# A change to a kernel

A Trainium2 kernel in raw Bass. Each change is traced through the code before it is run; then its result is given, and at the end why.

## The inputs

The reference program's inputs, by name, type and shape:

~~~text
x: float32 [32, 64, 512]
ctx_1024: float32 [32, 64, 128]
mask_SxS2_ff0: float32 [64, 64]
L0_attn_Wq_d: float32 [512, 12]
L0_attn_bq_d: float32 [12]
L0_attn_W_qk: float32 [12, 128]
L0_attn_b_qk: float32 [128]
L0_attn_Wkv_d: float32 [512, 4]
L0_attn_bkv_d: float32 [4]
L0_attn_Wv_u: float32 [4, 512]
L0_attn_bv_u: float32 [512]
L0_attn_Wo: float32 [512, 512]
L0_attn_bo: float32 [512]
L0_ffn_W_up: float32 [512, 512]
L0_ffn_gate_w: float32 [4, 512]
L0_ffn_expert_bias: float32 [4]
L0_ffn_lora_A: float32 [4, 8, 512]
L0_ffn_lora_B: float32 [4, 512, 8]
L1_attn_up_w: float32 [128, 512]
L1_attn_gate_w: float32 [128, 512]
L1_attn_local_point: float32 [128]
L1_attn_local_approx_output: float32 [512, 128]
L1_attn_fuse_weight: float32 [512, 128, 6]
L1_attn_discount_factor: float32 [6]
L1_attn_ffn_gate_w: float32 [1248, 512]
L1_attn_ffn_up_w: float32 [1248, 512]
L1_attn_ffn_down_w: float32 [512, 1248]
L1_xattn_Wq: float32 [64, 64]
L1_xattn_Wk: float32 [64, 64]
L1_xattn_Wv: float32 [64, 64]
L1_xattn_Wskip: float32 [64, 64]
L1_ffn_gate_w: float32 [512, 8]
L1_ffn_up_w: float32 [512, 1024]
L1_ffn_down_w: float32 [1024, 512]
L1_ffn_fc1_w: float32 [512, 256]
L1_ffn_fc2_w: float32 [256, 512]
L1_ffn_expert_w: float32 [256, 256]
L1_ffn_ln_gamma: float32 [512]
L1_ffn_ln_beta: float32 [512]
~~~

## The kernel

This version passes the check below. Parts that the changes do not touch are left out, as marked.

~~~python
import math
from contextlib import ExitStack
import concourse.bass as bass
from concourse import mybir
F32 = mybir.dt.float32
F16 = mybir.dt.float16
BF16 = mybir.dt.bfloat16
ALU = mybir.AluOpType
ACT = mybir.ActivationFunctionType
AX = mybir.AxisListType
NSEQ, S, D = 32, 64, 512
TOK = NSEQ * S
NT = TOK // 128
KB = D // 128
NC = 4
TC = NT // NC
CH = 128 * TC
EPS = 1e-5
H = 32
# ... lines 20 to 24 left out
WS = 2.0 ** 8
# ... lines 26 to 64 left out
def wait_apart(eng, sem, value, marks):
    eng.wait_ge(sem, value)
    eng.sem_inc(marks, 1)
# ... lines 68 to 72 left out
        last = nc.tensor.transpose(ps[:, 128 * k:128 * k + 128], xn[:, 128 * k:128 * k + 128], held.ident[:])
# ... lines 74 to 110 left out
def update_tile(v, nc, held, c, i, ready, x_sum, scale, read, marks, credit=1):
# ... lines 112 to 116 left out
def stats_tile(v, nc, held, c, i, read, read_at, marks):
    apart, stats = marks
# ... lines 119 to 128 left out
def soft_unit(nc, v, sems, bufs, u, slot, credit=0):
    s_ready, top_ready, t_ready, sub_ready = sems
    p_s, top, prob = bufs
    scores = p_s[:, 2 * slot:2 * slot + 2, :].rearrange("p b (h k) -> p (b h) k", k=S)
# ... lines 133 to 142 left out
def transpose_unit(nc, pe, held, sems, p_t, prob, u, slot):
    exp_ready, pt_ready, t_ready = sems
# ... lines 145 to 152 left out
def high_pt(nc, act, sems, pt, p_t, u, slot, credit=0):
    t_ready, v_ready, pt_high = sems
# ... lines 155 to 164 left out
def stage_a(nc, held, a):
    with ExitStack() as es:
        def sb(name, shape, dt=F32):
            return es.enter_context(nc.sbuf_tensor("a_" + name, shape, dt))
        def sem(name):
            held.used_up.append(nc.alloc_semaphore("a_" + name))
            return held.used_up[-1]
        def pb(name, shape):
            return es.enter_context(nc.psum_tensor("a_" + name, shape, F32))
# ... lines 174 to 176 left out
        bd = held.bd
# ... lines 178 to 186 left out
        pt = [sb("pt_high", [128, 3, 2, D], F16), sb("pt_low", [128, 3, 2, D], F16)]
# ... lines 188 to 193 left out
        wv_bd = spare[:, 4 * D:4 * D + 512].rearrange("p (o h d) -> p o h d", o=4, h=H)
        bv_rep = spare[:, 4 * D + 512:4 * D + 1024].rearrange("p (o n) -> p o n", o=4)
        sel_wv = spare[:, 4 * D + 1024:4 * D + 1152].rearrange("p (o h) -> p o h", o=4)
        bvo = spare[0:2, 4 * D + 1536:5 * D + 1536]
# ... lines 198 to 213 left out
        p_st = pb("p_st", [128, 2, D])
        p_v = pb("p_v", [128, D])
        p_m = pb("p_m", [128, D])
        p_f = pb("p_f", [128, 2, D])
        vb_clear, xn_ready, tr_ready, xt_ready, lat_ready, kf_ready, kh_ready, keys_ready, bd_ready, vt_ready, \
# ... lines 219 to 221 left out
            fold_ready, wvo_read, y_high, y_low, growth_ready, growth_exp, delta_ready, par_v, masks_ready, next_clear, kt_in, cd_in, next_high, next_ks, next_low, next_vb, par_a, par_b, par_c = (sem(n) for n in (
# ... lines 223 to 234 left out
        last = {4: ("Y", NC - 1, 0), 6: ("P", NC - 1, 0), 7: ("Y", NC - 1, 1)}
# ... lines 236 to 238 left out
        after = {N: [("P", NC - 1, 1), ("Y", NC - 1, 2)], N + 1: [("P", NC - 1, 2)]}
# ... lines 240 to 254 left out
        held.rs_steps = 4 * NC - 2
# ... lines 256 to 259 left out
        with nc.Block() as block:
            @block.sync
            def _(sp):
# ... lines 263 to 267 left out
                def spread(c):
                    sp.wait_ge(keys_ready, c + 1)
                    sp.wait_ge(bd_clear, 2)
                    if c >= 2:
                        sp.wait_ge(st_ready, 2 * TC * (c - 1))
                    for h in range(2, 8):
                        for r in range(3):
                            p = slice(32 * r + DL * h, 32 * r + DL * h + DL)
                            fetch(bd[p, c % 2, :, h, :], keys[p, :].rearrange("p (b k) -> p b k", k=S), bd_in)
# ... lines 277 to 308 left out
            def _(pool):
# ... lines 310 to 358 left out
                def rstd_next(c):
                    tiles = slice(TC * c, TC * c + TC)
                    pool.wait_ge(stats, TC * (c + 1))
                    nc.gpsimd.tensor_scalar(held.ve[:, tiles], held.mv[:, tiles, 1], EPS, None,
                                            ALU.add).then_inc(held.rs_ready, 1)
                    pool.wait_ge(held.rs_ready, 2 * NC + 2 * c + 1)
                    nc.gpsimd.tensor_tensor(held.rstd[:, tiles, 0], held.ve[:, tiles], held.mhalf[:, tiles],
                                            ALU.pow).then_inc(held.rs_ready, 1)
# ... lines 367 to 422 left out
            def _(v):
                made = 0
# ... lines 425 to 428 left out
                def stats_x(c):
                    v.wait_ge(x_in[c], 16)
                    for i in range(TC):
                        nc.vector.bn_stats(xst[:, i, :], held.X[:, TC * c + i, :]).then_inc(x_stats, 1)
# ... lines 433 to 436 left out
                def norm(c, i):
                    v.wait_ge(held.rs_ready, 2 * c + 2)
                    if TC * c + i >= 2:
                        v.wait_ge(tr_ready, TC * c + i - 1)
                    norm_tile(nc, held, xn[:, i % 2, :], TC * c + i).then_inc(xn_ready, 1)
# ... lines 442 to 451 left out
                def spread(c, heads):
                    v.wait_ge(keys_ready, c + 1)
                    v.wait_ge(bd_clear, 1 + c % 2)
                    if c >= 2:
                        v.wait_ge(st_ready, 2 * TC * (c - 1))
                    for h in heads:
                        nc.vector.tensor_scalar(bd[0:PR, c % 2, :, h, :], keys[0:PR, :].rearrange("p (b k) -> p b k", k=S),
                                                held.mask_a[:, h:h + 1], None, ALU.mult).then_inc(bd_ready, 1)
                def values(c):
                    v.wait_ge(vt_ready, c + 1)
                    v.wait_ge(vb_clear, 4)
                    if c >= 2:
                        v.wait_ge(v_ready, 2 * TC * (c - 1))
# ... lines 465 to 468 left out
                    for h in range(2):
                        r = slice(64 * h, 64 * h + 64)
                        v.wait_ge(vb_high, 2 * c + h + 1)
                        nc.vector.tensor_tensor(vb[1][r, c % 2, :, h, 0:DL], vt[r], vb[0][r, c % 2, :, h, 0:DL],
                                                ALU.subtract).then_inc(vb_ready, 1)
# ... lines 474 to 476 left out
                    nc.vector.scalar_tensor_tensor(qs[r, c % 2, g, :], bank(("Q", c, g))[r], 1.0 / WS,
                                                   qs[r, c % 2, g, :], ALU.mult, ALU.subtract).then_inc(q_low, 1)
                def peak(n):
                    v.wait_ge(s_ready, n + 1)
                    if n >= 2:
                        v.wait_ge(m_ready, n - 1)
                    nc.vector.tensor_reduce(top[:, n % 2, :], p_s[:].rearrange("p b (h k) -> p (b h) k", k=S),
                                            AX.X, ALU.max).then_inc(top_ready, 1)
                def norm_z(t):
                    c, i = t // TC, t % TC
                    sums = p_v[:, 0:2 * UH * (DL + 1)].rearrange("p (s h n) -> p s h n", s=2, n=DL + 1)
                    v.wait_ge(v_ready, 2 * t + 2)
                    nc.vector.reciprocal(rec[:], sums[:, :, :, DL]).then_inc(rec_ready, 1)
                    if c:
                        v.wait_ge(zt_ready, c)
                    v.wait_ge(rec_ready, t + 1)
                    nc.vector.tensor_tensor(z[:, i, :, :, :], sums[:, :, :, 0:DL],
                                            rec[:].rearrange("p s (h a) -> p s h a", a=1)
                                            .broadcast_to([128, 2, UH, DL]), ALU.mult).then_inc(z_ready, 1)
# ... lines 496 to 499 left out
                def update(c, i):
                    t = TC * c + i
                    v.wait_ge(o_ready, t + 1)
                    nc.vector.scalar_tensor_tensor(held.X[:, t, :], bank(("P" if c == NC - 1 else "O", c, i)), 1.0 / (AS * WS),
                                                   held.X[:, t, :], ALU.mult, ALU.add).then_inc(x_read, 1)
                def measure(c, i):
                    t = TC * c + i
                    v.wait_ge(x_read, t + 1)
                    nc.vector.bn_stats(held.st[:, i, :], held.X[:, t, :]).then_inc(bn_ready, 1)
                    v.wait_ge(bn_ready, t + 1)
                    nc.vector.bn_aggr(held.mv[:, t, :], held.st[:, i, :]).then_inc(stats, 1)
# ... lines 511 to 520 left out
                def latent_weights():
# ... lines 522 to 529 left out
                    nc.vector.tensor_scalar(held.kq_bias[:], kq_raw, held.ident[:, 96 + 2 * QL:97 + 2 * QL], AS,
                                            ALU.add, ALU.mult).then_inc(wkq_ready, 1)
                def query_weights():
                    qr = slice(96, 97 + 2 * QL)
                    step(nc.vector.tensor_scalar(wqk_s[qr, :, :], wqk_raw[qr, :, :], WS, None, ALU.mult))
                    v.wait_ge(cast, made)
# ... lines 536 to 541 left out
                    v.wait_ge(cast, made)
# ... lines 543 to 546 left out
                def spread_wv():
                    v.wait_ge(par_v, 32)
                    v.wait_ge(pat, 13)
                    for o in range(4):
                        nc.vector.tensor_tensor(
                            wv_bd[:, o, :, :], wv_t[:, o:o + 1, :].broadcast_to([128, H, DL]),
                            sel_wv[:, o, :].rearrange("p (h a) -> p h a", a=1).broadcast_to([128, H, DL]),
                            ALU.mult).then_inc(wv_ready, 1)
                def spread_bv():
                    for o in range(4):
# ... lines 557 to 572 stand in the diff
                                                   ALU.mult, ALU.subtract).then_inc(wvo_read, 1)
                def make_onehot():
                    v.wait_ge(par_c, 160)
                    v.wait_ge(pat, 17)
                    step(nc.vector.tensor_reduce(held.mask_b[:], sel_b, AX.X, ALU.add))
                    step(nc.vector.tensor_reduce(mask_top, mask4, AX.X, ALU.max))
                    for m in (0, 64):
                        step(nc.vector.tensor_tensor(held.onehot[:, m:m + 64], held.ident[:, 0:64], held.ident[:, 64:128],
                                                     ALU.add))
                    v.wait_ge(cast, made)
                    nc.vector.tensor_scalar(held.mask_bs[:], held.mask_b[:], AS, None, ALU.mult).then_inc(masks_ready, 1)
                    step(nc.vector.tensor_scalar(mask4, mask4, mask_top, DH ** 0.5 * XS * AS, ALU.subtract, ALU.mult))
                def make_masks():
                    v.wait_ge(cast, made)
                    step(nc.vector.tensor_copy(held.mk01[:], mask4))
                    v.wait_ge(cast, made)
                    step(nc.vector.tensor_tensor(mask_rest, mask4, held.mk01[:], ALU.subtract))
                    v.wait_ge(cast, made)
                    step(nc.vector.tensor_copy(held.mk01[64:128, :], mask_rest[64:128, :]))
                    step(nc.vector.tensor_copy(held.mk2[:], mask_rest))
                    v.wait_ge(cast, made)
# ... lines 594 to 619 left out
                        low_y(0)
                def after_peak(c, j):
# ... lines 622 to 630 stand in the diff
                            make_masks()
                        if j == 5:
                            make_rest()
                    if j == (6 if c == 0 else 1) and c + 2 < NC:
                        norm(c + 2, 0)
                        norm(c + 2, 1)
                    if j == 7 and c + 2 < NC:
                        norm(c + 2, 2)
                        norm(c + 2, 3)
# ... lines 640 to 647 left out
                    if more and 3 <= j < 5:
                        spread(c + 1, range(j - 3, j - 2))
# ... lines 650 to 653 left out
                nc.vector.memset(bd[0:96, 0, :, :, :], 0.0).then_inc(bd_clear, 1)
                v.wait_ge(pat, 9)
                step(nc.vector.tensor_reduce(held.mask_a[:], sel_a, AX.X, ALU.add))
                step(nc.vector.tensor_reduce(sel_q, held.ident[:, 96 + QL:96 + 2 * QL], AX.X, ALU.add))
                step(nc.vector.tensor_reduce(held.sel_low[:], held.ident[:, 32:64], AX.X, ALU.add))
                nc.vector.tensor_copy(held.ident16[:], held.ident[:]).then_inc(id_ready, 1)
# ... lines 660 to 665 stand in the diff
                spread_wv()
                for i in range(TC):
                    norm(0, i)
# ... lines 669 to 687 stand in the diff
                    if n + 1 < N:
                        peak(n + 1)
# ... lines 690 to 704 left out
                v.wait_ge(stats, NT)
            @block.scalar
            def _(act):
# ... lines 708 to 722 left out
                def high_query(c, g):
# ... lines 724 to 726 left out
                    nc.scalar.activation(qs[0:PR, c % 2, g, :], bank(("Q", c, g))[0:PR], ACT.Copy,
                                         scale=1.0 / WS).then_inc(q_high, 1)
# ... lines 729 to 759 left out
                def expo(n):
                    act.wait_ge(st_ready, n + 1)
                    if n >= 2:
                        act.wait_ge(pt_ready, n - 1)
                    nc.scalar.activation(ex[:, n % 2, :, :], p_st[:], ACT.Exp,
                                         scale=DL ** -0.5 / (AS * AS)).then_inc(exp_ready, 1)
                def high_p(n):
                    act.wait_ge(exp_ready, n + 1)
                    if n >= 3:
                        act.wait_ge(v_ready, n - 2)
                    nc.scalar.activation(pt[0][:, n % 3, :, :], ex[:, n % 2, :, :], ACT.Copy).then_inc(pt_high, 1)
# ... lines 771 to 775 left out
                def high_weights(q):
                    part = slice(PC * q, PC * q + PC)
                    act.wait_ge(wc_in, 16)
                    nc.scalar.activation(held.wc_hi[:, part], raw[:, q, :], ACT.Copy, scale=WS).then_inc(wc_high, 1)
# ... lines 780 to 822 left out
            def _(pe):
                def claim(use):
# ... lines 825 to 831 left out
                    if kind == "V":
                        pe.wait_ge(vb_ready, 2 * c + 2)
# ... lines 834 to 867 left out
                        last = nc.tensor.matmul(bank(("Q", c, g))[0:PR],
                                                w[0:KQ, g, :, :].rearrange("p a n -> p (a n)"), keys[0:KQ, :],
                                                start=w is held.wqk[0], stop=w is held.wqk[1])
                    last.then_inc(q_ready, 1)
                def turn_z(c):
                    pe.wait_ge(z_ready, TC * c + TC)
# ... lines 874 to 882 left out
                def output(c, i):
                    pe.wait_ge(zt_low, c + 1)
                    pe.wait_ge(wvo_read, 4)
# ... lines 886 to 896 left out
                def turn_y(i):
                    pe.wait_ge(z_ready, TC * (NC - 1) + i + 1)
# ... lines 899 to 903 left out
                                                    held.ident[r, r], start=True, stop=True)
                    last.then_inc(zt_ready, 1)
# ... lines 906 to 912 stand in the diff
                def fold_bvo(os):
                    pe.wait_ge(wv_ready, 8)
                    for o in os:
                        nc.tensor.matmul(p_st[:, 1, :], bv_rep[:, o, :], wo[:, o, :], start=o == 0, stop=False)
                    if 3 in os:
                        nc.tensor.matmul(p_st[:, 1, :], held.ones[0:1, :], bo, start=False, stop=True).then_inc(fold_ready, 1)
                def front(use):
                    kind, c, i = use
                    claim(use)
# ... lines 922 to 937 left out
                def scores(n):
                    c, i, slot = n // 8, n % 8 // 2, n % 2
                    if c:
                        pe.wait_ge(bd_in, 288 * c)
                    pe.wait_ge(bd_ready, 8 + 2 * c)
                    pe.wait_ge(q_low, 4 * c + 2 * slot + 2)
                    if n:
                        pe.wait_ge(top_ready, n)
                    for gi in range(2):
                        for s in range(2):
                            at = 128 * i + 64 * s
                            last = nc.tensor.matmul(p_s[64 * s:64 * s + 64, gi, :],
                                                    qs[0:PR, c % 2, 2 * slot + gi, at:at + 64],
                                                    bd[0:PR, c % 2, 2 * i + s, :, :].rearrange("p h k -> p (h k)"),
                                                    start=True, stop=True)
                    last.then_inc(s_ready, 1)
# ... lines 954 to 961 left out
                def keep_warm(times):
                    for _ in range(times):
                        nc.tensor.matmul(p_m[0:96, :], held.ident16[:, 0:96],
                                         held.ident16[:].rearrange("p (a n) -> p a n", a=1).broadcast_to([128, 4, 128]),
                                         start=True, stop=True)
                def scores_t(n):
                    c, i, slot = n // 8, n % 8 // 2, n % 2
# ... lines 969 to 975 stand in the diff
                        at = 128 * i + 64 * s
                        for hp in range(4):
                            last = nc.tensor.matmul(p_st[:, s, 128 * hp:128 * hp + 128],
                                                    bd[:, c % 2, 2 * i + s, 2 * hp:2 * hp + 2, :]
# ... lines 980 to 982 left out
                    last.then_inc(st_ready, 1)
                def attend(n):
# ... lines 985 to 990 stand in the diff
                        for hp in range(4):
                            at = (DL + 1) * (UH * s + 8 * slot + 2 * hp)
                            last = mm3(nc, p_v[:, at:at + 2 * (DL + 1)],
# ... lines 994 to 996 left out
                    last.then_inc(v_ready, 1)
                pe.wait_ge(id_ready, 1)
                keep_warm(EARLY_WARM)
# ... lines 1000 to 1018 stand in the diff
                    if n == 7:
                        keep_warm(6)
                    if n + 1 < N:
                        scores(n + 1)
                    if n in TAIL:
                        keep_warm(TAIL[n])
                    if n >= 2:
# ... lines 1026 to 1031 stand in the diff
                            keep_warm(3)
                        for use in chunk_uses(n // 8, n % 8):
                            front(use)
                        keep_warm(WAITS.get(n, light(n // 8, n % 8)))
                    else:
                        for use in after[n]:
                            if use == ("P", NC - 1, 2):
                                keep_warm(5)
                            front(use)
# ... lines 1041 to 1048 left out
def part_b(nc, held, a, es):
    p = Part()
    if True:
        def sb(name, shape, dt=F32):
            return es.enter_context(nc.sbuf_tensor("b_" + name, shape, dt))
        def sem(name):
            return held.sems.enter_context(nc.semaphore("b_" + name))
# ... lines 1056 to 1058 left out
        kt, bd, ks, cd, vb = held.b_kt, held.b_bd, held.b_ks, held.b_cd, held.b_vb
        top = sb("top", [128, 2, UH], BF16)
        prob = held.wf_hi[:, 0:8 * D].bitcast(F32).rearrange("p (b h k) -> p b h k", b=2, h=UH)
        pt = [w[:, 8 * D:12 * D].rearrange("p (b q n) -> p b q n", b=2, q=2) for w in (held.wf_hi, held.wf_lo)]
        rec = sb("rec", [128, 2, UH])
        o = held.wf_lo[:, 0:4 * D].bitcast(F32).rearrange("p (b k q h d) -> p b k q h d", b=2, k=KB, q=4, h=2)
# ... lines 1065 to 1074 stand in the diff
        VW = 8
        ctx_b = a["ctx"].rearrange("(b k) n -> k b n", k=S)
        rs_at = held.rs_steps = held.rs_steps + 2
        held.rs_c = rs_at
        held.rs_steps += 2 * NC
        held.b_done = v_ready, VW + N
        held.b_outputs = z_ready, N
        if True:
            def sync(sp):
                def fetch(c, i):
# ... lines 1085 to 1094 left out
                    sp.wait_ge(vb_ready, VB * t + VB)
# ... lines 1096 to 1103 left out
            def gpsimd(pool):
                late = slice(NT - TC, NT)
                nc.gpsimd.tensor_scalar(held.ve[:, late], held.mv[:, late, 1], EPS, None, ALU.add).then_inc(held.rs_ready, 1)
# ... lines 1107 to 1110 left out
                nc.gpsimd.tensor_tensor(held.nmr[:], held.mv[:, :, 0], held.rstd[:, :, 0], ALU.mult).then_inc(nm_ready, 1)
                pool.wait_ge(nm_ready, 1)
                nc.gpsimd.tensor_scalar(held.nmr[:], held.nmr[:], -1.0, None, ALU.mult).then_inc(nm_ready, 1)
                pool.sem_inc(vb_ready, 3 * VB)
                pool.sem_inc(bd_ready, 5)
                def tile(c, i, fresh):
                    t, b = TC * c + i, i % 2
                    for h in range(2):
                        wait_apart(pool, vb_ready if h == 0 else bd_ready, VB * t + 2 * VB if h == 0 else 2 * t + 4,
                                   held.apart)
                        wait_apart(pool, ks_ready, 2 * t + h + 1, held.apart)
                        wait_apart(pool, bd_high, 2 * t + h + 1, held.apart)
# ... lines 1123 to 1126 left out
                    made = VB * t + 2 * VB
                    if fresh:
                        wait_apart(pool, cd_in[b], 32 * (TC // 2 * c + i // 2), held.apart)
                    wait_apart(pool, bd_ready, 2 * t + 5, held.apart)
                    nc.gpsimd.tensor_scalar(cd[:, b, :, :], cd[:, b, :, :], AS, None, ALU.mult).then_inc(vb_ready, 1)
                    wait_apart(pool, vb_ready, made + 1, held.apart)
                    wait_apart(pool, v_ready, 2 * t + 2, held.apart)
                    halves = [(slice(64 * h, 64 * h + 64), h) for h in range(2)]
                    part = slice(2 * i, 2 * i + 2)
                    for r, h in halves:
                        nc.gpsimd.tensor_copy(vb[0][r, part, :, h, 0:DH],
                                              cd[r, b, :, :].rearrange("p b (g d) -> p b g d", g=G8)
                                              ).then_inc(vb_ready, 1)
                    for r, h in halves:
                        wait_apart(pool, vb_ready, made + 2 + h, held.apart)
# ... lines 1142 to 1147 stand in the diff
                def rstd_next(c):
                    tiles = slice(TC * c, TC * c + TC)
                    pool.wait_ge(stats, TC * c + TC)
                    pool.wait_ge(vb_ready, VB * (min(TC * c + 2 * TC, NT) + 2))
                    rstd_steps(nc, pool, held, tiles, held.rs_c + 2 * c)
                    pool.wait_ge(held.rs_ready, held.rs_c + 2 * c + 2)
                    nc.gpsimd.tensor_tensor(held.nmr[:, tiles], held.mv[:, tiles, 0], held.rstd[:, tiles, 0],
                                            ALU.mult).then_inc(held.nmr_ready, 1)
                    pool.wait_ge(held.nmr_ready, 2 * c + 1)
                    nc.gpsimd.tensor_scalar(held.nmr[:, tiles], held.nmr[:, tiles], -1.0, None,
                                            ALU.mult).then_inc(held.nmr_ready, 1)
# ... lines 1159 to 1165 stand in the diff
                    norm_tile(nc, held, xn[:, t % 2, :], t).then_inc(xn_ready, 1)
                def low_x(t):
# ... lines 1168 to 1171 left out
                def peak(n):
                    slot = n % 2
                    v.wait_ge(s_ready, n + 1)
                    if n >= 2:
                        v.wait_ge(sub_ready, n - 1)
                    nc.vector.tensor_reduce(top[:, slot, :],
                                            p_s[:, 2 * slot:2 * slot + 2, :].rearrange("p b (h k) -> p (b h) k", k=S),
# ... lines 1179 to 1184 stand in the diff
                    v.wait_ge(v_ready, VW + n + 1)
# ... lines 1186 to 1191 stand in the diff
                        rec[:, slot, :].rearrange("p (k q a) -> p k q a", k=KB, a=1).broadcast_to([128, KB, 4, DH]),
                        ALU.mult).then_inc(z_ready, 1)
                def add(t):
# ... lines 1195 to 1203 stand in the diff
                norm(0)
                norm(1)
                low_x(0)
                low_x(1)
                for n in range(-2, N + 2):
                    if n >= N - 2:
                        norm_o(n - 2)
                    if 0 <= n < N:
# ... lines 1212 to 1218 stand in the diff
                        p.c.low(v, 1)
                    if n == N - 1:
                        p.c.gate(v, 0)
                    if n + 2 < N:
# ... lines 1223 to 1230 stand in the diff
                    act.wait_ge(nm_ready, 2)
                    act.wait_ge(tr_ready, t - 1)
                    nc.scalar.activation(xn[:, t % 2, :], held.X[:, t, :], ACT.Identity, bias=held.nmr[:, t:t + 1],
                                         scale=held.rstd[:, t, 0:1]).then_inc(xn_ready, 1)
# ... lines 1235 to 1262 left out
                def high_p(n):
                    if n >= 2:
                        act.wait_ge(v_ready, VW + n - 1)
                    for b in range(2):
                        act.wait_ge(t_ready, 2 * n + b + 1)
                        nc.scalar.activation(pt[0][:, n % 2, b, :], p_t[:, b, :], ACT.Copy, scale=PS).then_inc(pt_high, 1)
# ... lines 1269 to 1296 left out
            def tensor(pe):
                pe.sem_inc(v_ready, VW)
# ... lines 1299 to 1303 left out
                def scores(n):
                    slot, t = n % 2, n // 2
                    pe.wait_ge(xt_ready, t + 1)
                    pe.wait_ge(bd_ready, 2 * t + 5)
                    if n >= 2:
                        pe.wait_ge(exp_ready, n - 1)
                    banks = (2 * slot, 2 * slot + 1)
                    for r in banks:
                        nc.tensor.matmul(p_s[:, r, :], held.onehot[:],
                                         held.mk01[:].rearrange("p (a k) -> p a k", a=1).broadcast_to([128, 8, S]),
                                         start=True, stop=False)
                    for q, r in enumerate(banks):
                        half = slice(64 * q, 64 * q + 64)
                        nc.tensor.matmul(p_s[:, r, :], held.onehot[half, :],
                                         held.mk2[half, :].rearrange("p (a k) -> p a k", a=1).broadcast_to([64, 8, S]),
                                         start=False, stop=False)
                    for k in range(KB):
                        for term, (x, w) in enumerate(((xt[0], bd[0]), (xt[0], bd[1]), (xt[1], bd[0]))):
                            for s in range(2):
                                seq = slice(128 * (t % TC) + 64 * s, 128 * (t % TC) + 64 * s + 64)
                                for r in banks:
                                    pair = slice(32 * r, 32 * r + 32)
                                    last = nc.tensor.matmul(p_s[64 * s:64 * s + 64, r, 128 * k:128 * k + 128],
                                                            x[pair, k, seq], w[pair, :, k, seq],
                                                            start=False, stop=k == KB - 1 and term == 2)
                    last.then_inc(s_ready, 1)
# ... lines 1330 to 1338 left out
                def turn_p(n):
                    pe.wait_ge(exp_ready, n + 1)
                    for q in range(2):
                        if n:
                            pe.wait_ge(pt_ready, 2 * n + q - 1)
# ... lines 1344 to 1348 left out
                def attend(n):
                    slot, t = n % 2, n // 2
                    pe.wait_ge(pt_ready, 2 * n + 2)
                    pe.wait_ge(vb_ready, VB * t + 3 * VB)
                    if n:
                        pe.wait_ge(z_ready, n)
# ... lines 1355 to 1363 left out
                def keep_warm(times):
                    for _ in range(times):
                        nc.tensor.matmul(p_v, held.ident16[:],
                                         held.ident16[:].rearrange("p (a n) -> p a n", a=1).broadcast_to([128, 4, 128]),
                                         start=True, stop=True)
# ... lines 1369 to 1393 left out
def part_c(nc, held, a, es):
    def sb(name, shape, dt=F32):
        return es.enter_context(nc.sbuf_tensor("c_" + name, shape, dt))
    def sem(name):
        return held.sems.enter_context(nc.semaphore("c_" + name))
# ... lines 1399 to 1412 left out
    xn_ready, t_ready, hi_ready, xt_ready, aux_ready, gated, zp_ready, zt_ready, zh_ready, zl_ready, zc_ready, ident_ready, lora_hi, \
        lora_lo, out_ready, updated, stats = (sem(n) for n in (
# ... lines 1415 to 1419 left out
    held.rs_d = held.rs_steps - 2 * NC
    p = Part()
    p.stats, p.updated, p.zp_ready, p.xt_ready = stats, updated, zp_ready, xt_ready
# ... lines 1423 to 1463 left out
    def measure(v, t):
        stats_tile(v, nc, held, t // TC, t % TC, updated, t + 1, (held.apart, stats))
# ... lines 1466 to 1490 left out
    def norm(act, t):
        act.wait_ge(held.nmr_ready, 2 * (t // TC) + 2)
        if t >= 2:
            act.wait_ge(t_ready, t - 1)
        nc.scalar.activation(xn[:, t % 2, :], held.X[:, t, :], ACT.Identity, bias=held.nmr[:, t:t + 1],
                             scale=held.rstd[:, t, 0:1]).then_inc(xn_ready, 1)
# ... lines 1497 to 1591 left out
    p.low, p.norm, p.trans, p.high, p.aux, p.main, p.gate = low, norm, trans, high, aux, main, gate
    p.gpsimd, p.vector, p.scalar, p.tensor = gpsimd, vector, scalar, tensor
    return p
def part_d(nc, held, a, es, c_part):
    if True:
        def sb(name, shape, dt=F32):
            return es.enter_context(nc.sbuf_tensor(name, shape, dt))
        def sem(name):
            return held.sems.enter_context(nc.semaphore("d_" + name))
# ... lines 1601 to 1605 left out
        xn_ready, t_ready, hi_ready, xt_ready, up_ready, terms_in, sg_ready, keep_ready, val_ready, \
            hh_ready, h_ready, down_done, y_ready, y_read, stats = (sem(n) for n in (
# ... lines 1608 to 1622 left out
        if True:
# ... lines 1624 to 1667 left out
            def vector(v):
# ... lines 1669 to 1678 left out
                def norm(c, i):
                    if i == 0:
                        v.wait_ge(held.rs_ready, held.rs_e)
                    v.wait_ge(t_ready, TC * c + i + 1)
                    norm_tile(nc, held, xn[:, i % 2, :], TC * c + i).then_inc(xn_ready, 1)
# ... lines 1684 to 1746 left out
                def add(i):
                    t = NT - TC + i
                    v.wait_ge(y_ready, t + 1)
                    nc.vector.scalar_tensor_tensor(held.X[:, t, :], p_y[:, i, :], 1.0 / (HS * WS), held.X[:, t, :],
                                                   ALU.mult, ALU.add).then_inc(y_read, 1)
                def measure(i):
                    stats_tile(v, nc, held, NC - 1, i, y_read, NT - TC + i + 2, (held.apart, stats))
# ... lines 1754 to 1894 left out
def part_e(nc, held, a, es):
    M = 128
    NJ = 2 * KB
    XB = 6
    def sb(name, shape, dt=F32):
        return es.enter_context(nc.sbuf_tensor("e_" + name, shape, dt))
    def sem(name):
        return held.sems.enter_context(nc.semaphore("e_" + name))
# ... lines 1903 to 1931 left out
    held.rs_e = held.rs_steps
# ... lines 1933 to 1977 left out
    def norm(v, t):
        v.wait_ge(held.rs_ready, held.rs_e + 2 * (t // TC) + 2)
        if t >= XB:
            v.wait_ge(o_ready, t - XB + 1)
        norm_tile(nc, held, xn[:, t % XB, :], t).then_inc(xn_ready, 1)
# ... lines 1983 to 2039 left out
    def expo(act, t):
# ... lines 2041 to 2045 left out
        scores = score_banks(t).rearrange("p (j m) -> p j m", j=NJ)
# ... lines 2047 to 2080 left out
    def scores(pe, t):
        pe.wait_ge(xn_ready, t + 1)
        pe.wait_ge(keys_ready, t + 1)
        if t >= 2:
            pe.wait_ge(exp_ready, t - 1)
        for k in range(KB):
            for s, half in enumerate(halves):
                last = nc.tensor.matmul(score_banks(t)[:, D * s + 128 * k:D * s + 128 * k + 128],
                                        xn[half, t % XB, 128 * k:128 * k + 128], keys[half, t % 3, s, :],
                                        start=True, stop=True)
        last.then_inc(s_ready, 1)
# ... lines 2092 to 2130 left out
    e.norm, e.soft, e.total, e.update, e.scores, e.fold_values, e.values, e.output, e.transposes = \
# ... lines 2132 to 2134 left out
def part_f(nc, held, a, out, es, e):
    if True:
        def sb(name, shape, dt=F32):
            return es.enter_context(nc.sbuf_tensor("f_" + name, shape, dt))
        def sem(name):
            return held.sems.enter_context(nc.semaphore("f_" + name))
# ... lines 2141 to 2165 left out
        held.rs_f = held.rs_steps
        held.rs_steps += 2 * NC
        f = Part()
        if True:
# ... lines 2170 to 2224 left out
            def vector(v):
# ... lines 2226 to 2295 left out
                def spread(pair):
                    at = 2 * (NT - TC) + 4 * pair
                    for i in (2 * pair, 2 * pair + 1):
                        v.wait_ge(y_read, NT - TC + i + 2)
                        nc.vector.bn_stats(yst[:, i, :], y[:, i, :]).then_inc(y_steps, 1)
                    for j, i in enumerate((2 * pair, 2 * pair + 1)):
                        v.wait_ge(y_steps, at + j + 1)
                        nc.vector.bn_aggr(ymv[:, i, :], yst[:, i, :]).then_inc(y_steps, 1)
# ... lines 2304 to 2451 left out
def share_buffers(nc, held, es):
    def sb(name, shape, dt=F32):
        return es.enter_context(nc.sbuf_tensor(name, shape, dt))
# ... lines 2455 to 2461 left out
    held.d_xn, held.d_xt, held.d_hid, held.d_sg, held.d_hf, held.d_term = xn, xt, hid, sg, hf, term
def stages_bcdef(nc, held, a, out):
    with ExitStack() as es:
        held.p_up = es.enter_context(nc.psum_tensor("p_up", [128, 4, D], F32))
        held.p_y = es.enter_context(nc.psum_tensor("p_y", [128, TC, D], F32))
        held.nmr = es.enter_context(nc.sbuf_tensor("nmr", [128, NT], F32))
        held.nmr_ready = held.sems.enter_context(nc.semaphore("nmr_ready"))
# ... lines 2469 to 2510 left out
def build(nc, a, out):
    held = Held()
    with ExitStack() as es:
        def sb(name, shape, dt=F32):
            return es.enter_context(nc.sbuf_tensor(name, shape, dt))
        held.sems = es
        held.used_up = []
        held.apart = es.enter_context(nc.semaphore("apart"))
        held.rs_ready = es.enter_context(nc.semaphore("rs_ready"))
        held.rs_steps = 0
        held.X = sb("X", [128, NT, D])
        held.mv = sb("mv", [128, NT, 2])
        held.st = sb("st", [128, TC, 6])
        held.mvc = sb("mvc", [128, TC, 2])
        held.ve = sb("ve", [128, NT])
        held.rstd = sb("rstd", [128, NT, 1])
        held.mhalf = sb("mhalf", [128, NT])
        held.ident = sb("ident", [128, 128])
        held.ones = sb("ones", [128, 128])
        held.onehot = sb("onehot", [128, 128], BF16)
        held.ident16 = sb("ident16", [128, 128], BF16)
        held.mask_a = sb("mask_a", [96, 8])
        held.mask_b = sb("mask_b", [128, 2])
        held.mask_bs = sb("mask_bs", [128, 2])
        held.mk01 = sb("mk01", [128, S], BF16)
        held.mk2 = sb("mk2", [128, S], BF16)
        held.nlp = sb("nlp", [128, 1])
        held.growth = sb("growth", [128, G6])
        held.gam = sb("gam", [128, D])
        held.bet = sb("bet", [128, D])
        held.ebias = sb("ebias", [128, EX4])
        held.rank = sb("rank", [128, EX4])
        held.wd_hi = sb("wd_hi", [128, DW], F16)
        held.wd_lo = sb("wd_lo", [128, DW], F16)
# ... lines 2545 to 2550 left out
        held.b_bd = [views["bd_" + n].rearrange("p (h k t) -> p h k t", h=2, k=KB) for n in ("high", "low")]
        held.b_vb = [views["vb_" + n].rearrange("p (b g h d) -> p b g h d", b=2 * TC, g=G8, h=2) for n in ("high", "low")]
        held.b_kt = views["kt"].bitcast(F32).rearrange("p (b k n) -> p b k n", b=2, k=KB)
        held.b_ks = views["ks"].bitcast(F32)
        held.b_cd = views["cd"].bitcast(F32).rearrange("p (a b n) -> p a b n", a=2, b=2)
        held.wd_raw = sb("wd_raw", [128, 2, PD])
        held.wd_in = [es.enter_context(nc.semaphore(f"wd_in_{b}")) for b in range(2)]
        held.wc_hi, held.wc_lo = (held.wd_hi[:, DW - n * CW:DW - n * CW + CW] for n in (2, 1))
        held.lora_raw = held.wd_hi[:, DW - 2 * CW - 2 * D:DW - 2 * CW].bitcast(F32)
        held.lora = held.wd_hi[:, DW - 2 * CW - 3 * D:DW - 2 * CW - 2 * D]
        if True:
            with ExitStack() as first:
                def sf(name, shape, dt=F32):
                    return first.enter_context(nc.sbuf_tensor(name, shape, dt))
# ... lines 2565 to 2573 left out
        held.wf_hi = sb("wf_hi", [128, FW], F16)
        held.wf_lo = sb("wf_lo", [128, FW], F16)
# ... lines 2576 to 2623 left out
~~~

## The check

Each version is built for the chip and then run in the instruction-level simulator with its race detector on. The run must end, and the outputs must be finite and agree with the reference within bounds. A version can fail by a data race, a semaphore race, a deadlock, NaN or inf, wrong values, a read of memory that it has not written, or a refusal by the build. The simulator fills memory that was never written with NaN and refuses most reads of bytes that still belong to an earlier tile.

## Change 1, to the kernel above

~~~diff
--- before.py
+++ after.py
@@ -557,16 +557,17 @@
                         nc.vector.tensor_scalar(bv_rep[:, o, :], held.ones[:], bv_col[:, o:o + 1], None,
                                                 ALU.mult).then_inc(wv_ready, 1)
                 def split_wvo():
-                    v.wait_ge(fold_ready, 1)
-                    p_wvo = p_st[:, 0, :]
+                    v.wait_ge(fold_ready, 2)
+                    p_wvo = p_v[:]
                     nc.vector.tensor_scalar(held.wvo[0][:], p_wvo, WS, None, ALU.mult).then_inc(wvo_read, 1)
-                    v.wait_ge(wvo_read, 1)
+                    v.wait_ge(wvo_read, 2)
                     nc.vector.scalar_tensor_tensor(held.wvo[1][:], p_wvo, WS, held.wvo[0][:],
                                                    ALU.mult, ALU.subtract).then_inc(wvo_read, 1)
+                def read_bvo():
+                    v.wait_ge(fold_ready, 1)
+                    nc.vector.tensor_scalar(bvo, p_st[0:2, 1, :], WS, None, ALU.mult).then_inc(wvo_read, 1)
                 def split_bvo():
-                    v.wait_ge(fold_ready, 2)
-                    nc.vector.tensor_scalar(bvo, p_st[0:2, 1, :], WS, None, ALU.mult).then_inc(wvo_read, 1)
-                    v.wait_ge(wvo_read, 3)
+                    v.wait_ge(wvo_read, 1)
                     step(nc.vector.tensor_copy(bvo_h, bvo))
                     v.wait_ge(cast, made)
                     nc.vector.scalar_tensor_tensor(held.bvo[:], bvo_h, held.ident[0:2, 1:2], bvo,
@@ -622,9 +623,12 @@
                     more = c + 1 < NC
                     if c == 0:
                         if j == 0:
+                            split_wvo()
+                        if j == 1:
                             stats_x(2)
-                        if j == 1:
+                        if j == 2:
                             make_onehot()
+                            split_bvo()
                         if j == 3:
                             stats_x(3)
                         if j == 4:
@@ -660,6 +664,7 @@
                 v.wait_ge(cast, made)
                 step(nc.vector.tensor_tensor(held.sel_low[:], held.sel_low[:], sel_q, ALU.add))
                 step(nc.vector.tensor_scalar(not_q, sel_q, -1.0, 1.0, ALU.mult, ALU.add))
+                nc.vector.memset(bd[0:96, 1, :, :, :], 0.0).then_inc(bd_clear, 1)
                 v.wait_ge(cast, made)
                 stats_x(0)
                 latent_weights()
@@ -669,19 +674,18 @@
                 spread_bv()
                 query_weights()
                 stats_x(1)
-                nc.vector.memset(bd[0:96, 1, :, :, :], 0.0).then_inc(bd_clear, 1)
                 make_keys(0)
-                spread(0, range(8))
+                spread(0, range(4))
                 values(0)
-                split_wvo()
+                spread(0, range(4, 8))
                 low_query(0, 0)
                 low_query(0, 1)
+                norm(1, 0)
+                norm(1, 1)
+                peak(0)
                 low_query(0, 2)
                 low_query(0, 3)
-                peak(0)
-                split_bvo()
-                norm(1, 0)
-                norm(1, 1)
+                read_bvo()
                 for n in range(N + 2):
                     if n < N:
                         before_peak(n // 8, n % 8)
@@ -906,7 +910,7 @@
                 def fold_wvo(o):
                     pe.wait_ge(par_b, 32)
                     pe.wait_ge(wv_ready, 4)
-                    last = nc.tensor.matmul(p_st[:, 0, :], wv_bd[:, o, :, :].rearrange("p h d -> p (h d)"),
+                    last = nc.tensor.matmul(p_v[:], wv_bd[:, o, :, :].rearrange("p h d -> p (h d)"),
                                             wo[:, o, :], start=o == 0, stop=o == 3)
                     if o == 3:
                         last.then_inc(fold_ready, 1)
@@ -969,7 +973,7 @@
                     pe.wait_ge(mx_ready, n + 1)
                     pe.wait_ge(delta_ready, 1 if c == 0 else 2)
                     if n == 0:
-                        pe.wait_ge(wvo_read, 3)
+                        pe.wait_ge(wvo_read, 1)
                     if n:
                         pe.wait_ge(exp_ready, n)
                     for s in range(2):
@@ -985,6 +989,8 @@
                     c, i, slot = n // 8, n % 8 // 2, n % 2
                     pe.wait_ge(pt_ready, n + 1)
                     pe.wait_ge(vb_ready, 2 * c + 2)
+                    if n == 0:
+                        pe.wait_ge(wvo_read, 3)
                     if slot == 0 and n:
                         pe.wait_ge(z_ready, n // 2)
                     for s in range(2):
@@ -1000,19 +1006,18 @@
                 fold_wvo(0)
                 for use in first:
                     if use[0] == "V":
-                        fold_wvo(3)
                         fold_bvo(range(0, 2))
                     front(use)
                     if use[0] == "T" and use[2] in (1, 3):
                         fold_wvo(1 + use[2] // 2)
                     if use[0] == "L":
                         latents(0, range(2, KB))
+                    if use[0] == "Q" and use[2] < 2:
+                        fold_bvo((2 + use[2],))
                     if use[0] == "Q" and use[2] == 1:
-                        fold_bvo(range(2, 4))
-                scores(0)
-                keep_warm(7)
+                        scores(0)
+                keep_warm(2)
                 turn_top(0)
-                keep_warm(6)
                 for use in second:
                     front(use)
                 for n in range(N + 2):
@@ -1026,6 +1031,8 @@
                         attend(n - 2)
                     if n < N:
                         scores_t(n)
+                        if n == 0:
+                            fold_wvo(3)
                         if n // 8 in (1, 2) and n % 8 in (4, 5):
                             keep_warm(2)
                         if n // 8 == NC - 1 and n % 8 == 3:
@@ -1065,10 +1072,11 @@
         p_s, p_t, p_x, p_v = held.p_up, held.p_y[:, 0:2, :], held.p_y[:, 2, :], held.p_y[:, 3, :]
         vb_ready, xn_ready, tr_ready, hi_ready, xt_ready, bd_high, bd_ready, ks_ready, \
             s_ready, top_ready, sub_ready, exp_ready, t_ready, pt_high, pt_ready, v_ready, rec_ready, \
-            z_ready, x_ready, bn_ready, stats, nm_ready = (sem(n) for n in (
+            z_ready, x_ready, x_last, bn_ready, stats, nm_ready = (sem(n) for n in (
                 "vb_ready", "xn_ready", "tr_ready", "hi_ready",
                 "xt_ready", "bd_high", "bd_ready", "ks_ready", "s_ready", "top_ready", "sub_ready", "exp_ready", "t_ready",
-                "pt_high", "pt_ready", "v_ready", "rec_ready", "z_ready", "x_ready", "bn_ready", "stats", "nm_ready"))
+                "pt_high", "pt_ready", "v_ready", "rec_ready", "z_ready", "x_ready", "x_last", "bn_ready", "stats", "nm_ready"))
+        own = NT - TC
         kt_in = [sem(f"kt_in_{b}") for b in range(2)]
         cd_in = [sem(f"cd_in_{b}") for b in range(2)]
         VB = 5
@@ -1142,6 +1150,14 @@
                         nc.gpsimd.tensor_tensor(vb[1][r, part, :, h, 0:DH],
                                                 cd[r, b, :, :].rearrange("p b (g d) -> p b g d", g=G8),
                                                 vb[0][r, part, :, h, 0:DH], ALU.subtract).then_inc(vb_ready, 1)
+                    if t >= TC:
+                        add(t - TC, made + VB)
+                def add(t, values_done):
+                    pool.wait_ge(vb_ready, values_done)
+                    wait_apart(pool, z_ready, 2 * t + 2, held.apart)
+                    nc.gpsimd.tensor_tensor(held.X[:, t, :], held.X[:, t, :],
+                                            o[:, t % 2, :, :, :, :].rearrange("p k q h d -> p (k q h d)"),
+                                            ALU.add).then_inc(x_ready, 1)
                 tile(0, 1, False)
                 for i in range(2, TC):
                     tile(0, i, True)
@@ -1159,7 +1175,9 @@
                 for c in range(1, NC):
                     for i in range(TC):
                         tile(c, i, True)
-                    rstd_next(c - 1)
+                        if c >= 2 and i == 1:
+                            rstd_next(c - 2)
+                rstd_next(NC - 2)
                 rstd_next(NC - 1)
             def vector(v):
                 def norm(t):
@@ -1179,6 +1197,11 @@
                                             AX.X, ALU.max, negate=True).then_inc(top_ready, 1)
                 def low_p(n):
                     low_pt(nc, v, pt_high, pt_ready, pt, p_t, n, n % 2)
+                def added(t):
+                    if t < own:
+                        v.wait_ge(x_ready, t + 1)
+                    else:
+                        v.wait_ge(x_last, t - own + 1)
                 def norm_o(n):
                     slot, t = n % 2, n // 2
                     sums = p_v[:, 0:2 * KB * VC].rearrange("p (k q n) -> p k q n", k=KB, n=DH + 1)
@@ -1186,6 +1209,8 @@
                     nc.vector.reciprocal(rec[:, slot, :].rearrange("p (k q) -> p k q", k=KB),
                                          sums[:, :, :, DH]).then_inc(rec_ready, 1)
                     v.wait_ge(rec_ready, n + 1)
+                    if t >= 2:
+                        added(t - 2)
                     nc.vector.tensor_tensor(
                         o[:, t % 2, :, 2 * slot:2 * slot + 2, :, :].rearrange("p k q h d -> p k (q h) d"),
                         sums[:, :, :, 0:DH],
@@ -1195,9 +1220,9 @@
                     v.wait_ge(z_ready, 2 * t + 2)
                     nc.vector.tensor_tensor(held.X[:, t, :], held.X[:, t, :],
                                             o[:, t % 2, :, :, :, :].rearrange("p k q h d -> p (k q h d)"),
-                                            ALU.add).then_inc(x_ready, 1)
+                                            ALU.add).then_inc(x_last, 1)
                 def measure(t):
-                    v.wait_ge(x_ready, t + 1)
+                    added(t)
                     nc.vector.bn_stats(held.st[:, t % TC, :], held.X[:, t, :]).then_inc(bn_ready, 1)
                     v.wait_ge(bn_ready, t + 1)
                     nc.vector.bn_aggr(held.mv[:, t, :], held.st[:, t % TC, :]).then_inc(stats, 1)
@@ -1212,7 +1237,7 @@
                         low_p(n)
                     if 2 <= n < N - 2:
                         norm_o(n - 2)
-                    if n >= 2 and n % 2:
+                    if n % 2 and n // 2 - 1 >= own:
                         add(n // 2 - 1)
                     if n == N - 2:
                         p.c.low(v, 0)
@@ -1223,8 +1248,9 @@
                         peak(n + 2)
                     if n >= 0 and n % 2 == 0 and n // 2 + 2 < NT:
                         low_x(n // 2 + 2)
-                    if n >= 4 and n % 2 == 0:
-                        measure(n // 2 - 2)
+                    if n >= 6 and n % 2 == 0:
+                        measure(n // 2 - 3)
+                measure(NT - 2)
                 measure(NT - 1)
             def scalar(act):
                 def norm(t):
~~~

### Trace

1. Hunks in order.
 - `split_wvo`: reads `p_v` instead of `p_st[:, 0, :]`, waits `fold_ready` 2. New `read_bvo`; `split_bvo` keeps the rest.
 - `after_peak`, c == 0: j=0 `split_wvo`, j=1 `stats_x(2)`, j=2 `make_onehot` and `split_bvo`.
 - The `bd[0:96, 1]` memset is earlier; `spread(0)` is split around `values(0)`; `norm(1, *)` and `peak(0)` are earlier.
 - PE: `fold_wvo` targets `p_v`; `scores_t(0)` waits `wvo_read` 1; `attend(0)` waits 3; folds and `scores(0)` move.
 - Part B: adds for t < 12 go to Pool on `x_ready`; later ones stay on Vector on `x_last`. `norm_o` waits `added(t - 2)`; `rstd_next` and `measure` move.

2. `fold_ready`. `fold_bvo((3,))` after Q1 gives 1. `fold_wvo(3)` after `scores_t(0)` gives 2. Both come from PE, whose matmuls complete in program order by the Trainium skill's TensorE page. `read_bvo` waits 1 and `split_wvo` waits 2, each matching its own producer.

3. `wvo_read` on Vector: `read_bvo` 1, `split_wvo` 2 and 3, the last line of `split_bvo` 4. The inner wait in `split_wvo` is 2, after its high half. `split_bvo` waits 1, after `bvo` is written. `output` still waits 4. The counts agree.

4. Does a PE write meet a Vector read in one bank? `p_st` bank 1: `scores_t(0)` waits `wvo_read` 1, so `read_bvo` has ended. `p_v`: the two readers give 2 and 3, and `attend(0)` waits 3. The fold's starts are `o == 0` and `o == 3` stops, with no printed write to `p_v` between; the bank map of `front` is left out. Warm-up writes go to `p_m`.

5. Can Vector block on `fold_ready` 2? At n=0 it has issued `peak(1)`, needing `scores(1)`, which PE issues before `scores_t(0)`. That needs `mx_ready` 1, `delta_ready` 1 and `wvo_read` 1. In the old code `peak(2)` at n=1 already required PE to pass `scores_t(0)`; the only new work skipped before it is `stats_x(2)`, which feeds statistics of chunk 2. No cycle appears.

6. Startup order. Old Vector ran `low_query(0, 2..3)` before `peak(0)`, while PE ran `turn_top(0)` before `second`; hence Q2 and Q3 are in `first`. New `scores(0)` follows Q1 and needs `bd_ready` 8 and `q_low` 2. Vector issues `spread` 0..3, `values(0)`, `spread` 4..7, then low 0 and 1. Is V possibly after Q1, so that `values(0)` waits for a V that PE has not reached? The start flag closes this: old `fold_bvo(range(0, 2))` ran at V with `start=o == 0`, and o=2,3 ran at Q1; V must precede Q1 for the passing sum to be right. Whether V also precedes Q0 is in the omitted list; the `values(0)`-before-`low_query(0, 0)` order fits it.
 `norm(1, 0)` waits `rs_ready` 4 and `tr_ready` 3, both fed by chunk 0 transposes and the earlier `stats_x(1)`.

7. Longer lifetimes: `wv_bd`, `wo` block 3 and `bvo` in `spare`. `fold_wvo(3)` reads after `st_ready` 1, so a buffer that `expo(0)` writes would race if it aliased. The layout of `spare` is left out. `bvo` ends at 5·512+1536 = 4096 fp32. Printed writers such as `norm_z(0)` wait `v_ready` 2, behind `attend(1)`, hence behind the fold. Nothing printed overlaps. The early memset touches `bd[0:96, 1]`, whose increment makes `bd_clear` 2 in Vector order; the thresholds 1 and 2 still hold.

8. Pool coverage. `tile` runs t=1..15, and `t >= TC` gives adds 0..11; `own = 16 - 4 = 12`. Vector adds at odd n with n//2-1 ≥ 12: n=27,29,31,33 give 12..15. Each X tile is updated once.
 `vb_ready`: preset 15, five per tile, so after tile t it is 5t+15 = `made + VB`. At t=4 this is 35. The wait matches.
 All operands are fp32 in SBUF, allowed on GpSimd.

9. Reuse of `o[:, t % 2]`. Pool add(t) waits `z_ready` 2t+2, both halves. `norm_o` for t=2 waits `x_ready` 1 before overwriting slot 0; t=13 waits 12; t=14 waits `x_last` 1, made at n=27, before n=30. t=15 waits 2, made at n=29. Closed by `added(t - 2)`.

10. Cycle through Pool? `norm_o` of tile t needs Pool tile t+2. Pool there waits `v_ready` 2t+6, less preset 8: 2t-2 attends, through tile t-2. At t=4: 6 attends, done. At t=13, tile 15 needs 24 attends, tiles 0..11. `bd_high` is ACT's, its loop left out; `ks_ready` has no producer among the printed lines. `low_x(t + 2)` comes at n=2t, before `norm_o(2t)` at n=2t+2.

11. `rstd_next(0)` follows tile 9: needs `stats` 4, `measure(3)` at n=12. Vector by n=12 needs at most `added(3)`; Pool has added 0..5. `vb_ready` is 60 against 50.
 `rstd_next(1)` after tile 13: `measure(7)` at n=20, at most `added(7)`; Pool has 0..9; 80 against 70.
 `rstd_next(2)` after tile 15: 90 against 90, `measure(11)` at n=28. `rstd_next(3)` last: `stats` 16. Order of `rs_ready` stays 0,1,2,3.
 `measure` runs n=6..32 even, tiles 0..13, then 14 and 15: sixteen.

12. Could Pool's X write meet ACT's norm read of the same tile? `z_ready` follows attend, scores, `xt_ready` and the transpose of that norm, a chain through semaphores. `measure` waits `added(t)`. The held `b_outputs` value `z_ready` 32 also implies Pool's reads of `o` ended, since `norm_o(26)` waited `x_ready` 12. Tiles 12..15 stay with Vector. One more semaphore is taken; the total cannot be formed.

13. Weighing: no count mismatches and no cycle is visible. The riskiest new access is Pool's read of `o` against `norm_o`, closed by `added(t - 2)`. What remains is the omitted aliasing of `spare` and the `front` bank map, with a race as the likeliest alternative. The forecast is a pass.

Verdict before the run: it passes the check (chance of passing: 80 in 100).

### Result

The version passed the check. It also gave the right result on a Trainium2 chip.

## Why change 1 passed

A near version failed with a data race:

~~~text
RaceCondition: Single-core race (core 0)
WRITE(wf_lo) without proper synchronization with prior op READ(wf_lo) which is Pool instruction #214, but this WRITE is only synchronized with Pool instructions through #207.
Prior Instruction I-4353 :  PL TensorTensor out=[dt.float32@X_set+5632:[[8192, 128], [1, 512]]] in=[dt.float32@X_set+5632:[[8192, 128], [1, 512]], dt.float32@wf_lo_set+512:[[4624, 128], [1, 512]]] op=AluOpType.add  update:S[b_x_ready]++1
[cut]
~~~

From that version to this one (the hunks that bear on the fault; 2 others are left out):

~~~diff
--- before.py
+++ after.py
@@ -1073,8 +1073,9 @@
         vb_ready, xn_ready, tr_ready, hi_ready, xt_ready, bd_high, bd_ready, ks_ready, \
             s_ready, top_ready, sub_ready, exp_ready, t_ready, pt_high, pt_ready, v_ready, rec_ready, \
-            z_ready, x_ready, bn_ready, stats, nm_ready = (sem(n) for n in (
+            z_ready, x_ready, x_last, bn_ready, stats, nm_ready = (sem(n) for n in (
                 "vb_ready", "xn_ready", "tr_ready", "hi_ready",
                 "xt_ready", "bd_high", "bd_ready", "ks_ready", "s_ready", "top_ready", "sub_ready", "exp_ready", "t_ready",
-                "pt_high", "pt_ready", "v_ready", "rec_ready", "z_ready", "x_ready", "bn_ready", "stats", "nm_ready"))
+                "pt_high", "pt_ready", "v_ready", "rec_ready", "z_ready", "x_ready", "x_last", "bn_ready", "stats", "nm_ready"))
+        own = NT - TC
         kt_in = [sem(f"kt_in_{b}") for b in range(2)]
         cd_in = [sem(f"cd_in_{b}") for b in range(2)]
@@ -1195,4 +1198,9 @@
                 def low_p(n):
                     low_pt(nc, v, pt_high, pt_ready, pt, p_t, n, n % 2)
+                def added(t):
+                    if t < own:
+                        v.wait_ge(x_ready, t + 1)
+                    else:
+                        v.wait_ge(x_last, t - own + 1)
                 def norm_o(n):
                     slot, t = n % 2, n // 2
@@ -1203,5 +1211,5 @@
                     v.wait_ge(rec_ready, n + 1)
                     if t >= 2:
-                        v.wait_ge(x_ready, t - 1)
+                        added(t - 2)
                     nc.vector.tensor_tensor(
                         o[:, t % 2, :, 2 * slot:2 * slot + 2, :, :].rearrange("p k q h d -> p k (q h) d"),
@@ -1213,7 +1221,7 @@
                     nc.vector.tensor_tensor(held.X[:, t, :], held.X[:, t, :],
                                             o[:, t % 2, :, :, :, :].rearrange("p k q h d -> p (k q h d)"),
-                                            ALU.add).then_inc(x_ready, 1)
+                                            ALU.add).then_inc(x_last, 1)
                 def measure(t):
-                    v.wait_ge(x_ready, t + 1)
+                    added(t)
                     nc.vector.bn_stats(held.st[:, t % TC, :], held.X[:, t, :]).then_inc(bn_ready, 1)
                     v.wait_ge(bn_ready, t + 1)
~~~

The likeliest break is the reuse of `o[:, t % 2]`, a view of `wf_lo`. Pool now reads it in `add(t)` for tiles 0 to 11, while Vector still reads it for 12 to 15.

In this version Pool alone increments `x_ready`, and Vector increments `x_last`. `norm_o(26)`, tile 13, runs at n=28 and calls `added(11)`, which waits `x_ready` 12. Only twelve Pool adds can make that count, so Pool's read of slot 1 has ended.

In the near version Vector's `add` also incremented `x_ready`. Vector had seen 11 from `measure(10)` at n=26. Its own `add(12)` at n=27 supplied one more, so `v.wait_ge(x_ready, t - 1)` could pass at 12 with Pool's `add(11)` unfinished. The message fits: the prior Pool read has X offset 5632 = 11·512 and `wf_lo_set+512`, slot 1, and the write was synchronized only through Pool #207, not #214. The message does not name the writer; it is likely the `o` write of `norm_o(26)`.

The rule is that a threshold proves a producer finished only if no other engine's increment can fill it. It follows from the code's counts, and the message confirms the missing order. For Pool and Vector the Trainium skill's architecture overview adds that engines run in parallel and synchronize only through semaphores.

The trace in hindsight. Step 9 decided it, with step 8's split of the adds: `x_ready` 12 for tile 13, and `x_last` 1 and 2 for tiles 14 and 15. It counted the two semaphores correctly but never stated why one shared count would fail. One step said too much: step 5 called `stats_x(2)` the only work newly held back, but `split_bvo`, which ran before `peak(2)` in the old code, now stands behind it too, in `after_peak(0, 2)`. Its conclusion that no cycle appears is borne out by the run. The other steps hold. Steps 4, 6 and 7 rested on left-out lines: the bank map of `front`, the list `first` and the layout of `spare`. Step 5 left the producers of `mx_ready` and `delta_ready` unseen, and step 10 those of `bd_high` and `ks_ready`. The passing check settles these doubts for the simulator; the separate chip run gave the right result.

To carry over. When part of a loop's work moves to another engine but both engines keep incrementing one semaphore, check each wait for whether the second engine's increment can stand in for the first engine's unfinished one, above all at the tile where the work changes hands.
